# A change to a kernel

A Trainium2 kernel in Tile. Each change is traced through the code before it is run; then its result is given, and at the end why.

## The inputs

The reference program's inputs, by name, type and shape:

~~~text
x: float32 [8, 100, 1024]
ctx_2048: float32 [8, 722, 1024]
L0_attn_Wq: float32 [1024, 1024]
L0_attn_Wk: float32 [1024, 1024]
L0_attn_Wv: float32 [1024, 2048]
L0_attn_Wg: float32 [1024, 2048]
L0_attn_Wo: float32 [2048, 1024]
L0_attn_g_norm_weight: float32 [256]
L0_xattn_wq: float32 [1024, 2048]
L0_xattn_wk: float32 [1024, 512]
L0_xattn_wv: float32 [1024, 512]
L0_xattn_wo: float32 [2048, 1024]
L0_xattn_wk_ctx: float32 [1024, 512]
L0_xattn_wv_ctx: float32 [1024, 512]
L0_xattn_q_norm_w: float32 [128]
L0_xattn_k_norm_w: float32 [128]
L0_ffn_w_gate: float32 [4096, 1024]
L0_ffn_w_up: float32 [4096, 1024]
L0_ffn_w_down: float32 [1024, 4096]
~~~

## The kernel

This version passes the check below.

~~~python
import math
import concourse.bass as bass
import concourse.tile as tile
from concourse import bass_isa, mybir
from concourse.masks import make_identity
from concourse._compat import with_exitstack
F32 = mybir.dt.float32
FR = mybir.dt.float32r
AF = mybir.ActivationFunctionType
ALU = mybir.AluOpType
PSUM = bass.MemoryType.PSUM
DRAM = bass.MemoryType.DRAM
RED = bass_isa.ReduceOp
P = 128
B, T, D = 8, 100, 1024
NB = 4
N = NB * T
KT = D // P
QT = KT // 2
SC, SH = 722, 362
SN = [SH, SC - SH]
NC = 7
ORDER = (6, 5, 0, 1, 2, 3, 4)
C5 = SC - 5 * P
R6 = SC + T - 6 * P
NH1 = 8
NKV = 4
NHID = 32
GRP = 8
CUT = 5 * T
NEG = -1.0e30
LN_EXP = "natural_log_exp_and_others"
@with_exitstack
def decoder_layer(ctx, tc, xT, cT, w1, wo1, w2, wo2, wc, w3, wd, gw, qw, kw, trig, dec, mask, out):
    nc = tc.nc
    def sbuf(name, bufs, side=None):
        return tc.tile_pool(name=name, bufs=bufs, side=side, reuse_waits="tile")
    cp = ctx.enter_context(sbuf("const", 1))
    wp = ctx.enter_context(sbuf("wp", 1))
    dr = ctx.enter_context(tc.tile_pool(name="dr", bufs=1, space=DRAM))
    ps = ctx.enter_context(tc.tile_pool(name="ps", bufs=1, space=PSUM))
    banks = {"a": 3, "s": 4, "v": 1}
    def bank(tag):
        return ps.tile([P, 512], F32, tag=tag, name=tag, bufs=banks[tag])
    def f32(ap):
        return ap.bitcast(F32)
    def bt(ap):
        return ap.rearrange("p (b t) -> p b t", b=NB)
    def split(dst, src):
        split2(dst[:, 0], dst[:, 1], src)
    def split2(hi, lo, src):
        nc.scalar.copy(hi, src)
        nc.vector.tensor_tensor(lo, src, f32(hi), ALU.subtract)
    def load_w(src):
        st = wp.tile([P, KT * P], F32, tag="wst", name="wst", bufs=3)
        nc.sync.dma_start(out=st, in_=src)
        w = wp.tile([P, 2, KT * P], FR, tag="w", name="w", bufs=4)
        split(w, st)
        return w
    def load_ws(i):
        w = wp.tile([P, 2, KT * P], FR, tag="w", name="w", bufs=4)
        nc.sync.dma_start(out=f32(w), in_=f32(wcd[i]))
        return w
    def mm3(acc, lh, ll, rh, rl, start, stop):
        nc.tensor.matmul(acc, lh, rh, start=start, stop=False)
        nc.tensor.matmul(acc, lh, rl, start=False, stop=False)
        nc.tensor.matmul(acc, ll, rh, start=False, stop=stop)
    def pairs(ps):
        return ps[:, :4 * T].rearrange("p (b l t) -> p b l t", b=2, l=2)
    def mm_sum(acc, lh, ll, r):
        nc.tensor.matmul(acc, lh, r, start=True, stop=False)
        nc.tensor.matmul(acc[:, 0], ll, r[:, 0], start=False, stop=True)
    def fold(pool, dst, acc):
        n = acc.shape[0]
        t = pool.tile([P, 2, T], F32, tag="fold", name="fold")[0:n]
        nc.scalar.copy(t, acc[:, :, 1])
        nc.vector.tensor_tensor(dst, acc[:, :, 0], t, ALU.add)
    def mmw(acc, w, k, rh, rl, start, stop):
        c = slice(k * P, (k + 1) * P)
        mm3(acc, w[:, 0, c], w[:, 1, c], rh, rl, start, stop)
    turn = [0]
    def acc_tag():
        turn[0] += 1
        return "aaasss"[turn[0] % 6]
    def proj(w, z, n=N, tag="a"):
        acc = bank(tag)[:, :n]
        for k in range(KT):
            t = z[k // QT]
            mmw(acc, w, k, t[:, 0, k % QT, :n], t[:, 1, k % QT, :n], k == 0, k == KT - 1)
        return acc
    def ln_exp():
        tc.keep_in_program_order(nc.scalar.preload_act_table_set(LN_EXP))
    def inv_root(pool, ss, eps, n=N):
        r = pool.tile([P, n], F32, tag="r0", name="r0")
        nc.scalar.activation(r, ss, AF.Ln, bias=eps)
        nc.scalar.activation(r, r, AF.Exp, scale=-0.5)
        q = pool.tile([P, n], F32, tag="r1", name="r1")
        nc.scalar.activation(q, r, AF.Square)
        nc.vector.scalar_tensor_tensor(q, ss, eps, q, ALU.add, ALU.mult)
        nc.vector.scalar_tensor_tensor(q, q, 3.0, r, ALU.subtract, ALU.mult)
        return q
    def all_red(pool, x, tag, op=RED.add):
        y = pool.tile([P, N], F32, tag=tag, name=tag)
        nc.gpsimd.partition_all_reduce(y, x, P, op)
        return y
    def rope(pool, acc, cosw, sinw):
        t1 = pool.tile([P, N], F32, tag="t1", name="t1")
        t2 = pool.tile([P, N], F32, tag="t2", name="t2")
        a = bt(acc)
        h = P // 2
        nc.vector.tensor_tensor(bt(t1), a, cosw[:, None, :].to_broadcast([P, NB, T]), ALU.mult)
        nc.vector.tensor_tensor(bt(t2[0:h]), a[h:P], sinw[h:P, None, :].to_broadcast([h, NB, T]), ALU.mult)
        nc.vector.tensor_tensor(bt(t2[h:P]), a[0:h], sinw[0:h, None, :].to_broadcast([h, NB, T]), ALU.mult)
        nc.vector.tensor_tensor(t1, t1, t2, ALU.add)
        return t1
    def tokens_first(pool, acc):
        vt = pool.tile([P, N], F32, tag="vt", name="vt", bufs=1)
        nc.scalar.copy(vt, acc)
        tr = bank("s")
        for b in range(NB):
            nc.tensor.transpose(tr[0:T, b * P:(b + 1) * P], vt[:, b * T:(b + 1) * T], ident)
        return tr[0:T]
    o1d = dr.tile([NH1, P, 2, 2, 2, N], FR, name="o1d")
    qd = dr.tile([NKV, 4, P, B, 2, T], FR, name="qd")
    kd = dr.tile([NKV, P, B, 2, T], FR, name="kd")
    vd = dr.tile([NKV, T, B, 2, P], FR, name="vd")
    o2d = dr.tile([B, P, NKV, 4, 2, T], FR, name="o2d")
    zd = dr.tile([2, P, KT, N], F32, name="zd")
    zd2 = dr.tile([2, P, KT, N], F32, name="zd2")
    wcd = dr.tile([2 * NKV, P, 2, KT * P], FR, name="wcd")
    bigpool = sbuf("big", 2 * KT // QT)
    bp = bigpool.__enter__()
    def big(shape):
        return bp.tile(shape, FR, tag="big", name="big")
    ident = cp.tile([P, P], F32, name="ident")
    make_identity(nc, ident)
    onem = cp.tile([P, P], F32, name="onem")
    nc.vector.memset(onem, 1.0 / D)
    def const(v, name):
        t = cp.tile([P, 1], F32, name=name)
        nc.vector.memset(t, v)
        return t
    eps_ln = const(1e-5, "eps_ln")
    eps_o = const(256e-5, "eps_o")
    eps_k = const(128e-6, "eps_k")
    rks = []
    for i in range(2):
        rk = cp.tile([P, 6], F32, name=f"rk{i}")
        nc.vector.memset(rk, 1.0)
        rks.append(rk)
    msk = cp.tile([P, 2, T], F32, name="msk")
    wts = cp.tile([P, 4], F32, name="wts")
    gws = cp.tile([P, 2], F32, name="gws")
    kws = cp.tile([P, 1], F32, name="kws")
    tq = cp.tile([P, 2, T], F32, name="tq")
    tk = cp.tile([P, 2, T], F32, name="tk")
    def load_constants(p):
        trg = p.tile([P, 4, T], F32, name="trg", bufs=1)
        dcy = p.tile([T, NH1, T], F32, name="dcy", bufs=1)
        nc.sync.dma_start(out=trg, in_=trig)
        nc.sync.dma_start(out=dcy, in_=dec)
        nc.sync.dma_start(out=msk, in_=mask)
        nc.sync.dma_start(out=wts[:, 0:2], in_=gw)
        nc.sync.dma_start(out=wts[:, 2:3], in_=qw)
        nc.sync.dma_start(out=wts[:, 3:4], in_=kw)
        nc.vector.tensor_scalar(gws, wts[:, 0:2], -8.0, None, ALU.mult)
        nc.vector.tensor_scalar(kws, wts[:, 3:4], -0.5 * math.sqrt(P), None, ALU.mult)
        nc.vector.tensor_scalar(tq, trg[:, 2:4], wts[:, 2:3], None, ALU.mult)
        nc.vector.tensor_scalar(tk, trg[:, 2:4], wts[:, 3:4], None, ALU.mult)
        return trg, dcy
    def out_proj(half, w, load_o, res, yp, ybufs, p, zp, dst):
        og = load_o(half)
        y = yp.tile([P, KT, N], F32, tag="y", name="y", bufs=ybufs)
        s1 = p.tile([P, N], F32, tag="s1", name="s1", bufs=2)
        first = 4 if half == 0 else 1
        for ms in [range(first)] + [[m] for m in range(first, KT)]:
            accs = [bank(("aaasaaaa", "sssaaass")[half][m])[:, :N] for m in ms]
            for c in range(2):
                for m, acc in zip(ms, accs):
                    wt = load_w(w[m, c])
                    for k in range(KT):
                        kt = c * KT + k
                        rh, rl = og(kt)
                        a = acc if len(rh.shape) == 2 else bt(acc)
                        mmw(a, wt, k, rh, rl, kt == 0, kt == 2 * KT - 1)
            for m, acc in zip(ms, accs):
                rs = yp.tile([P, N], F32, tag="rs", name="rs", bufs=2)
                nc.sync.dma_start(out=rs, in_=res[half, :, m])
                nc.vector.tensor_tensor(y[:, m], acc, rs, ALU.add)
                add_up(s1, y, m)
        z = [zp.tile([P, 2, QT, N], FR, tag="z", name="z") for _ in range(2)]
        norm(y, s1, p, lambda m: dst[half, :, m], z, idle_pe=half == 1)
        return z
    def add_up(s1, y, m):
        if m > 0:
            nc.vector.tensor_tensor(s1, y[:, 0] if m == 1 else s1, y[:, m], ALU.add)
    def norm(y, s1, p, dst, z=None, idle_pe=False):
        n = y.shape[2]
        mean = bank("s")[:, :n]
        nc.tensor.matmul(mean, onem, s1, start=True, stop=True)
        var = bank("v")[:, :n]
        s2 = None
        for m in range(KT):
            nc.vector.tensor_tensor(y[:, m], y[:, m], mean, ALU.subtract)
            sq = p.tile([P, n], F32, tag="sq", name="sq", bufs=2)
            nc.scalar.activation(sq, y[:, m], AF.Square)
            if idle_pe:
                nc.tensor.matmul(var, onem, sq, start=m == 0, stop=m == KT - 1)
            elif m == 0:
                s2 = sq
            else:
                s3 = p.tile([P, n], F32, tag="s2", name="s2", bufs=2)
                nc.vector.tensor_tensor(s3, s2, sq, ALU.add)
                s2 = s3
        if not idle_pe:
            nc.tensor.matmul(var, onem, s2, start=True, stop=True)
        vs = p.tile([P, n], F32, tag="vs", name="vs")
        nc.scalar.copy(vs, var)
        r = inv_root(p, vs, eps_ln, n)
        for m in range(KT):
            nc.vector.scalar_tensor_tensor(y[:, m], y[:, m], -0.5, r, ALU.mult, ALU.mult)
            if z is not None:
                split(z[m // QT][:, :, m % QT], y[:, m])
            nc.sync.dma_start(out=dst(m), in_=y[:, m])
    with sbuf("l1", 2) as p:
        x = []
        for half in range(2):
            z = [big([P, 2, QT, N]) for _ in range(2)]
            if half == 0:
                w0 = load_w(w1[0, 0])
            for k in range(0, KT, 2):
                xs = p.tile([P, 2, N], F32, tag="xs", name="xs", bufs=4)
                nc.sync.dma_start(out=xs, in_=xT[half, :, k:k + 2])
                for i in range(2):
                    split(z[k // QT][:, :, k % QT + i], xs[:, i])
            if half == 0:
                trg, dcy = load_constants(p)
            x.append(z)
        for h in range(NH1):
            qk = [[None, None], [None, None]]
            for i in range(2):
                w = w0 if h == 0 and i == 0 else load_w(w1[h, i])
                for half in range(2):
                    t = rope(p, proj(w, x[half]), trg[:, 2 * i], trg[:, 2 * i + 1])
                    d = p.tile([P, NB, 2, T], FR, tag=f"qk{i}", name="qk")
                    split2(d[:, :, 0], d[:, :, 1], bt(t))
                    qk[i][half] = d
            v = [[None, None], [None, None]]
            for blk in range(2):
                w = load_w(w1[h, 2 + blk])
                for half in range(2):
                    tr = tokens_first(p, proj(w, x[half]))
                    vv = p.tile([T, 2, NB * P], FR, tag=f"v{blk}", name="vv")
                    split(vv, tr)
                    v[half][blk] = vv
            oo, sq = [[None, None], [None, None]], [[None, None], [None, None]]
            for half in range(2):
                q, k = qk[0][half], qk[1][half]
                pf = p.tile([T, NB, T], F32, tag="pf", name="pf")
                for b in range(0, NB, 2):
                    s = pairs(bank("v")[0:T])
                    for i in range(2):
                        mm_sum(s[:, i], k[:, b + i, 0], k[:, b + i, 1], q[:, b + i])
                    fold(p, pf[:, b:b + 2], s)
                nc.vector.tensor_tensor(pf, pf, dcy[:, h, None, :].to_broadcast([T, NB, T]), ALU.mult)
                pp = p.tile([T, NB, 2, T], FR, tag="pp", name="pp")
                split2(pp[:, :, 0], pp[:, :, 1], pf)
                for blk in range(2):
                    vv = v[half][blk]
                    ot = p.tile([P, N], F32, tag=f"ot{blk}", name="ot")
                    for b in range(0, NB, 2):
                        o = pairs(bank("s"))
                        for i in range(2):
                            e = slice((b + i) * P, (b + i + 1) * P)
                            mm_sum(o[:, i], vv[:, 0, e], vv[:, 1, e], pp[:, b + i])
                        fold(p, bt(ot)[:, b:b + 2], o)
                    s_ = p.tile([P, N], F32, tag=f"sq{blk}", name="sq")
                    nc.scalar.activation(s_, ot, AF.Square)
                    oo[half][blk] = ot
                    sq[half][blk] = s_
                nc.vector.tensor_tensor(sq[half][0], sq[half][0], sq[half][1], ALU.add)
            w = load_w(wc[h])
            nc.sync.dma_start(out=f32(wcd[h]), in_=f32(w))
            wg = [load_w(w1[h, 4 + blk]) for blk in range(2)]
            g = [[None, None], [None, None]]
            for half in range(2):
                for blk in range(2):
                    gs = p.tile([P, N], F32, tag=f"g{blk}", name="gs")
                    nc.scalar.activation(gs, proj(wg[blk], x[half]), AF.Silu)
                    g[half][blk] = gs
            ln_exp()
            for half in range(2):
                r = inv_root(p, all_red(p, sq[half][0], "ss"), eps_o)
                for blk in range(2):
                    t = oo[half][blk]
                    nc.vector.scalar_tensor_tensor(t, t, gws[:, blk:blk + 1], r, ALU.mult, ALU.mult)
                    nc.vector.tensor_tensor(t, t, g[half][blk], ALU.mult)
                    of = p.tile([P, 2, N], FR, tag="of", name="of")
                    split(of, t)
                    nc.sync.dma_start(out=f32(o1d[h, :, half, blk]), in_=f32(of))
    def load_o1(half):
        t = [big([P, 2, 2, 2, N]) for _ in range(4)]
        for h in range(NH1):
            nc.sync.dma_start(out=f32(t[h // 2][:, h % 2]), in_=f32(o1d[h, :, half]))
        return lambda k: (t[k // 4][:, k // 2 % 2, k % 2, 0], t[k // 4][:, k // 2 % 2, k % 2, 1])
    z1pool = sbuf("z1", 4)
    z1p = z1pool.__enter__()
    with sbuf("ln1", 1) as p:
        z1 = [out_proj(half, wo1, load_o1, xT, p, 2, p, z1p, zd) for half in range(2)]
    kapool = sbuf("ka", 2, "right")
    ka = kapool.__enter__()
    with sbuf("l2", 2) as p:
        for kv in range(NKV):
            for i0, i1 in ((0, 4), (4, 6)) if kv == 0 else ((0, 2), (2, 4), (4, 6)):
                ws = [load_w(w2[kv, i]) for i in range(i0, i1)]
                for half in range(2):
                    bs = slice(half * NB, (half + 1) * NB)
                    for i in range(i0, i1):
                        acc = proj(ws[i - i0], z1[half], tag=acc_tag())
                        if i == 5:
                            tr = tokens_first(p, acc).rearrange("p (b d) -> p b d", b=NB)
                            vs = p.tile([T, NB, 2, P], FR, tag="vs", name="vs", bufs=1)
                            split2(vs[:, :, 0], vs[:, :, 1], tr)
                            nc.sync.dma_start(out=f32(vd[kv, :, bs]), in_=f32(vs))
                            continue
                        sq = p.tile([P, N], F32, tag="sq", name="sq")
                        nc.scalar.activation(sq, acc, AF.Square)
                        ss = all_red(p, sq, "ss")
                        tb = tq if i < 4 else tk
                        t = rope(p, acc, tb[:, 0], tb[:, 1])
                        r = inv_root(p, ss, eps_k)
                        nc.vector.scalar_tensor_tensor(
                            t, t, -0.5 if i < 4 else -0.5 * math.sqrt(P), r, ALU.mult, ALU.mult)
                        d = p.tile([P, NB, 2, T], FR, tag="d", name="d", bufs=3)
                        split2(d[:, :, 0], d[:, :, 1], bt(t))
                        nc.sync.dma_start(out=f32(qd[kv, i, :, bs] if i < 4 else kd[kv, :, bs]), in_=f32(d))
    z1pool.__exit__(None, None, None)
    y2pool = sbuf("y2", 1)
    y2p = y2pool.__enter__()
    with sbuf("cx", 2) as p, sbuf("c1", 1) as p1:
        for b in range(B):
            cz = []
            for hf in range(2):
                n = SN[hf]
                z = [big([P, 2, QT, SH]) for _ in range(2)]
                for k in range(0, KT, 2):
                    cs = wp.tile([P, KT * P], F32, tag="wst", name="cs", bufs=3)
                    cs = cs[:, :2 * n].rearrange("p (k n) -> p k n", k=2)
                    nc.sync.dma_start(out=cs, in_=cT[b, :, k:k + 2, hf * SH:hf * SH + n])
                    split(z[k // QT][:, :, k % QT:k % QT + 2, :n], cs)
                cz.append(z)
            for kv in range(NKV):
                kall = ka.tile([P, 2, SC + T], FR, tag="kall", name="kall")
                nc.sync.dma_start(out=f32(kall[:, :, SC:]), in_=f32(kd[kv, :, b]))
                vall = p.tile([P, NC, 2, P], FR, tag="vall", name="vall")
                nc.sync.dma_start(out=f32(vall[C5:P, 5]), in_=f32(vd[kv, 0:P - C5, b]))
                nc.sync.dma_start(out=f32(vall[0:R6, 6]), in_=f32(vd[kv, P - C5:T, b]))
                q = p.tile([P, 4, 2, T], FR, tag="q", name="q")
                nc.sync.dma_start(out=f32(q).rearrange("p h l t -> p h (l t)"),
                                  in_=f32(qd[kv, :, :, b]).rearrange("h p l t -> p h (l t)"))
                wk, wv = load_ws(2 * kv), load_ws(2 * kv + 1)
                sq = ka.tile([P, SC], F32, tag="ksq", name="ksq", bufs=1)
                ss = ka.tile([P, 6 * P], F32, tag="kss", name="kss", bufs=1)
                nc.gpsimd.memset(ss[:, SC:], 1.0)
                for hf in range(2):
                    n, at = SN[hf], slice(hf * SH, hf * SH + SN[hf])
                    acc = proj(wk, cz[hf], n)
                    nc.scalar.activation(sq[:, at], acc, AF.Square)
                    nc.gpsimd.partition_all_reduce(ss[:, at], sq[:, at], P, RED.add)
                    nc.scalar.activation(kall[:, 0, at], acc, AF.Copy, scale=kws)
                    nc.vector.scalar_tensor_tensor(kall[:, 1, at], acc, kws, f32(kall[:, 0, at]), ALU.mult, ALU.subtract)
                vt = p.tile([P, SC], F32, bufs=1, tag="cvt", name="cvt")
                for hf in range(2):
                    nc.scalar.copy(vt[:, hf * SH:hf * SH + SN[hf]], proj(wv, cz[hf], SN[hf]))
                for c0, c1, rows in ((0, 3, P), (3, 5, P), (5, 6, C5)):
                    tr = bank("s")
                    for c in range(c0, c1):
                        nc.tensor.transpose(tr[0:rows, (c - c0) * P:(c - c0 + 1) * P], vt[:, c * P:c * P + rows], ident)
                    src = tr[0:rows, 0:(c1 - c0) * P].rearrange("p (c d) -> p c d", d=P)
                    split2(vall[0:rows, c0:c1, 0], vall[0:rows, c0:c1, 1], src)
                row = dr.tile([6, P], F32, tag="row", name="row", bufs=2)
                nc.sync.dma_start(out=row.rearrange("c p -> (c p)")[None, :], in_=ss[0:1])
                rr = p.tile([P, 6], F32, tag="rr", name="rr")
                with nc.allow_non_contiguous_dma("a row turned into a column"):
                    nc.sync.dma_start(out=rr, in_=row.rearrange("c p -> p c"))
                r0 = p.tile([P, 6], F32, tag="rr0", name="rr0")
                nc.scalar.activation(r0, rr, AF.Ln, bias=eps_k)
                nc.scalar.activation(r0, r0, AF.Exp, scale=-0.5)
                r1 = p.tile([P, 6], F32, tag="rr1", name="rr1")
                nc.vector.tensor_tensor(r1, r0, r0, ALU.mult)
                nc.vector.scalar_tensor_tensor(r1, rr, eps_k, r1, ALU.add, ALU.mult)
                rk = rks[kv % 2]
                nc.vector.scalar_tensor_tensor(rk[:, 0:5], r1[:, 0:5], 3.0, r0[:, 0:5], ALU.subtract, ALU.mult)
                nc.vector.scalar_tensor_tensor(rk[0:C5, 5:6], r1[0:C5, 5:6], 3.0, r0[0:C5, 5:6], ALU.subtract, ALU.mult)
                s = p1.tile([P, NC, N], F32, tag="s", name="s")
                mx = p.tile([P, N], F32, tag="mx", name="mx")
                for j, c in enumerate(ORDER):
                    rows = R6 if c == 6 else P
                    sp = bank("s")[0:rows, :N]
                    kh, kl = (kall[:, i, c * P:c * P + rows] for i in range(2))
                    mm3(sp.rearrange("p (h t) -> p h t", h=4), kh, kl, q[:, :, 0], q[:, :, 1], True, True)
                    sc = s[0:rows, j]
                    if c >= 5:
                        nc.vector.scalar_tensor_tensor(
                            bt(sc), bt(sp), rk[:, 5:6] if c == 5 else 1.0,
                            msk[0:rows, c - 5, None, :].to_broadcast([rows, 4, T]), ALU.mult, ALU.add)
                    else:
                        nc.scalar.activation(sc, sp, AF.Copy, scale=rk[:, c:c + 1])
                        nc.vector.tensor_tensor(mx, s[:, 1] if j == 2 else mx, sc, ALU.max)
                    if j == 2:
                        nc.vector.tensor_tensor(mx[0:R6], mx[0:R6], s[0:R6, 0], ALU.max)
                mb = all_red(p, mx, "mb", RED.max)
                ph = p1.tile([P, NC, N], FR, tag="ph", name="ph")
                pl = p1.tile([P, NC, N], FR, tag="pl", name="pl")
                sm = p.tile([P, N], F32, tag="mx", name="sm")
                for j0, j1, rows in ((0, 1, R6), (1, 3, P), (3, 5, P), (5, 7, P)):
                    e = s[0:rows, j0:j1]
                    nc.vector.tensor_tensor(e, e, mb[0:rows, None, :].to_broadcast([rows, j1 - j0, N]), ALU.subtract)
                    nc.scalar.activation(e, e, AF.Exp)
                    split2(ph[0:rows, j0:j1], pl[0:rows, j0:j1], e)
                    for j in range(max(j0, 2), j1):
                        nc.vector.tensor_tensor(sm, s[:, 1] if j == 2 else sm, s[:, j], ALU.add)
                    if j0 == 1:
                        nc.vector.tensor_tensor(sm[0:R6], sm[0:R6], s[0:R6, 0], ALU.add)
                sb = all_red(p, sm, "mb")
                ov = bank("v")[:, :N]
                for j, c in enumerate(ORDER):
                    rows = R6 if c == 6 else P
                    mm3(ov, vall[0:rows, c, 0], vall[0:rows, c, 1], ph[0:rows, j], pl[0:rows, j], j == 0, j == NC - 1)
                r = p.tile([P, N], F32, bufs=1, tag="r0", name="r0")
                nc.scalar.activation(r, sb, AF.Ln)
                nc.scalar.activation(r, r, AF.Exp, scale=-1.0)
                nc.vector.tensor_tensor(sb, sb, r, ALU.mult)
                nc.vector.scalar_tensor_tensor(r, sb, 2.0, r, ALU.subtract, ALU.mult)
                of = p.tile([P, N], F32, bufs=1, tag="ofs", name="ofs")
                nc.vector.scalar_tensor_tensor(of, ov, -1.0, r, ALU.mult, ALU.mult)
                oh = p.tile([P, 4, 2, T], FR, bufs=1, tag="oh", name="oh")
                split2(oh[:, :, 0], oh[:, :, 1], bt(of))
                nc.sync.dma_start(out=f32(o2d[b, :, kv]), in_=f32(oh))
    def load_o2(half):
        t = [big([P, NB, 4, 2, T]) for _ in range(NKV)]
        for g in range(NKV):
            nc.sync.dma_start(
                out=f32(t[g]).rearrange("p b h l t -> p b (h l t)"),
                in_=f32(o2d[half * NB:(half + 1) * NB, :, g]).rearrange("b p h l t -> p b (h l t)"))
        return lambda k: (t[k // 4][:, :, k % 4, 0], t[k // 4][:, :, k % 4, 1])
    kapool.__exit__(None, None, None)
    z2p = ctx.enter_context(sbuf("z2", 4, "right"))
    with sbuf("lnp2", 1) as p:
        z2 = [out_proj(half, wo2, load_o2, zd, y2p, 1, p, z2p, zd2) for half in range(2)]
    y2pool.__exit__(None, None, None)
    bigpool.__exit__(None, None, None)
    with sbuf("ff", 2) as p, sbuf("ln3", 1) as lnp:
        y2 = p.tile([P, KT, 2 * N], F32, name="y2", bufs=1)
        for gr in range(NHID // GRP):
            hid = []
            step = 2 if gr == 0 else 1
            for i0 in range(0, GRP, step):
                ws = [(load_w(w3[gr * GRP + i, 0]), load_w(w3[gr * GRP + i, 1])) for i in range(i0, i0 + step)]
                hid += [p.tile([P, 2, 2 * N], FR, tag="hd", name="hd", bufs=GRP + 1) for _ in ws]
                for half in range(2):
                    at = slice(half * N, (half + 1) * N)
                    for hd, (wg, wu) in zip(hid[-step:], ws):
                        ag, au = (proj(w, z2[half], tag=acc_tag()) for w in (wg, wu))
                        gs = p.tile([P, N], F32, tag="gs", name="gs")
                        nc.scalar.activation(gs, ag, AF.Silu)
                        nc.vector.tensor_tensor(gs, gs, au, ALU.mult)
                        split(hd[:, :, at], gs)
            last = gr == NHID // GRP - 1
            if last:
                ln_exp()
            parts = [(0, N), (N, 2 * N)]
            for part in ([[(0, CUT)], [(CUT, 2 * N)]] if last else [parts]):
                s1 = lnp.tile([P, part[0][1] - part[0][0]], F32, tag="s1", name="s1", bufs=2) if last else None
                for m in range(KT):
                    w = load_w(wd[gr, m])
                    for a, e in part:
                        acc = bank(acc_tag())[:, :e - a]
                        for k in range(GRP):
                            mmw(acc, w, k, hid[k][:, 0, a:e], hid[k][:, 1, a:e], k == 0, k == GRP - 1)
                        y = y2[:, m, a:e]
                        rs = y
                        if gr == 0:
                            rs = p.tile([P, N], F32, tag="rs", name="rs")
                            nc.sync.dma_start(out=rs, in_=zd2[a // N, :, m])
                        nc.vector.tensor_tensor(y, rs, acc, ALU.add)
                        if last:
                            add_up(s1, y2[:, :, a:e], m)
                if last:
                    norm(y2[:, :, a:e], s1, lnp, lambda m: out[:, m, a:e], idle_pe=a > 0)
def _chunks(w, n):
    import numpy as np
    K, M = w.shape
    a = w.reshape(K // (n * P), n, P, M // P, P)
    return np.ascontiguousarray(a.transpose(3, 0, 2, 1, 4)).reshape(M // P, K // (n * P), P, n * P)
def _constants():
    import numpy as np
    inv = 1.0 / 10000.0 ** (np.arange(0, P, 2, dtype=np.float32) / np.float32(P))
    fr = np.arange(T, dtype=np.float32)[:, None] * inv.astype(np.float32)[None, :]
    cos, sin = np.cos(fr).T, np.sin(fr).T
    c = np.concatenate([cos, cos], 0)
    s = np.concatenate([sin, -sin], 0)
    sc = np.float32(P ** -0.5)
    trig = np.stack([c * sc, s * sc, c, s], 1).astype(np.float32)
    gamma = 1.0 - np.exp2(-5.0 - np.arange(NH1, dtype=np.float64))
    i = np.arange(T)
    diff = i[None, :] - i[:, None]
    d = np.where(diff[None] >= 0, np.exp2(np.log2(gamma)[:, None, None] * np.maximum(diff, 0)[None]), 0.0)
    dec = np.ascontiguousarray(d.transpose(1, 0, 2)).astype(np.float32)
    own = np.where(diff < 0, np.float32(NEG), np.float32(0.0)).astype(np.float32)
    mask = np.zeros((P, 2, T), np.float32)
    mask[C5:, 0] = own[:P - C5]
    mask[:R6, 1] = own[P - C5:]
    return trig, dec, mask
def kernel(**inputs):
    import numpy as np
    import concourse.bacc as bacc
    from concourse.bass_utils import run_bass_kernel_spmd as run
    a = {k: np.asarray(v) for k, v in inputs.items()}
    xT = a["x"].reshape(2, N, KT, P).transpose(0, 3, 2, 1)
    cT = a["ctx_2048"].reshape(B, SC, KT, P).transpose(0, 3, 2, 1)
    q, k, v, g = (_chunks(a["L0_attn_W" + c], KT)[:, 0] for c in "qkvg")
    w1 = np.concatenate([q[:, None], k[:, None], v.reshape(NH1, 2, P, -1), g.reshape(NH1, 2, P, -1)], 1)
    wo1 = _chunks(a["L0_attn_Wo"], KT)
    q, k, v = (_chunks(a["L0_xattn_w" + c], KT)[:, 0] for c in "qkv")
    w2 = np.concatenate([q.reshape(NKV, 4, P, -1), k[:, None], v[:, None]], 1)
    wo2 = _chunks(a["L0_xattn_wo"], KT)
    k, v = (_chunks(a["L0_xattn_w%s_ctx" % c], KT)[:, 0] for c in "kv")
    wc = np.stack([k, v], 1).reshape(2 * NKV, P, -1)
    g, u = (_chunks(a["L0_ffn_w_" + c].T, KT)[:, 0] for c in ("gate", "up"))
    w3 = np.stack([g, u], 1)
    wd = _chunks(a["L0_ffn_w_down"].T, GRP).transpose(1, 0, 2, 3)
    gw = a["L0_attn_g_norm_weight"].reshape(2, P).T
    qw = a["L0_xattn_q_norm_w"].reshape(P, 1)
    kw = a["L0_xattn_k_norm_w"].reshape(P, 1)
    trig, dec, mask = _constants()
    ins = dict(xT=xT, cT=cT, w1=w1, wo1=wo1, w2=w2, wo2=wo2, wc=wc, w3=w3, wd=wd, gw=gw, qw=qw, kw=kw,
               trig=trig, dec=dec, mask=mask)
    nc = bacc.Bacc("TRN2", target_bir_lowering=False, num_devices=1)
    arrays, args = {}, []
    for name, arr in ins.items():
        arr = np.ascontiguousarray(arr)
        arrays["in_" + name] = arr
        args.append(nc.dram_tensor("in_" + name, arr.shape, mybir.dt.from_np(arr.dtype), kind="ExternalInput").ap())
    args.append(nc.dram_tensor("out_y", (P, KT, 2 * N), F32, kind="ExternalOutput").ap())
    with tile.TileContext(nc, schedule_with_timeline_sim=True) as tc:
        decoder_layer(tc, *args)
    r = run(nc, [arrays], core_ids=[0])
    y = np.asarray(r.results[0]["out_y"])
    return np.ascontiguousarray(y.reshape(P, KT, B, T).transpose(2, 3, 1, 0)).reshape(B, T, D)
~~~

## The check

Each version is built for the chip and then run in the instruction-level simulator with its race detector on. The run must end, and the outputs must be finite and agree with the reference within bounds. A version can fail by a data race, a semaphore race, a deadlock, NaN or inf, wrong values, a read of memory that it has not written, or a refusal by the build. The simulator fills memory that was never written with NaN and refuses most reads of bytes that still belong to an earlier tile. Tile gives a tile its slot at its first write; tiles of one tag take their slots in the order in which the code first writes them, while other ready work may be reordered; a deadlock over slots is found when the kernel is built. The race detector takes semaphore waits and drains, with what follows from them, as order. Queue order serves between TensorE's matmuls and transposes, except in the row-tile case below; on another engine it does not order a compute instruction's write after an earlier compute instruction's read, whatever the distance. It also counts as data races, when nothing orders them, two engines on one PSUM bank and 32-partition quadrant, reads included; two matmuls from different row tiles of one tiling mode into one bank and quadrant; and two Pool instructions in which different Q7 cores both read or both write the same 16 partitions, the cores being counted from each operand's start partition. A wait on an engine's compute instruction covers its earlier compute instructions. Most reads of SBUF or PSUM bytes last written under another tensor's name are refused, padding included.

## Change 1, to the kernel above

~~~diff
--- before.py
+++ after.py
@@ -26,7 +26,7 @@
 NH1 = 8
 NKV = 4
 NHID = 32
-GRP = 8
+GRP = 4
 CUT = 5 * T
 NEG = -1.0e30
 LN_EXP = "natural_log_exp_and_others"
@@ -168,7 +168,7 @@
         nc.vector.tensor_scalar(tq, trg[:, 2:4], wts[:, 2:3], None, ALU.mult)
         nc.vector.tensor_scalar(tk, trg[:, 2:4], wts[:, 3:4], None, ALU.mult)
         return trg, dcy
-    def out_proj(half, w, load_o, res, yp, ybufs, p, zp, dst):
+    def out_proj(half, w, load_o, res, yp, ybufs, p, make_z, dst, after=None):
         og = load_o(half)
         y = yp.tile([P, KT, N], F32, tag="y", name="y", bufs=ybufs)
         s1 = p.tile([P, N], F32, tag="s1", name="s1", bufs=2)
@@ -188,8 +188,10 @@
                 nc.sync.dma_start(out=rs, in_=res[half, :, m])
                 nc.vector.tensor_tensor(y[:, m], acc, rs, ALU.add)
                 add_up(s1, y, m)
-        z = [zp.tile([P, 2, QT, N], FR, tag="z", name="z") for _ in range(2)]
+        z = make_z(half)
         norm(y, s1, p, lambda m: dst[half, :, m], z, idle_pe=half == 1)
+        if after is not None:
+            after(half, y)
         return z
     def add_up(s1, y, m):
         if m > 0:
@@ -306,7 +308,8 @@
     z1pool = sbuf("z1", 4)
     z1p = z1pool.__enter__()
     with sbuf("ln1", 1) as p:
-        z1 = [out_proj(half, wo1, load_o1, xT, p, 2, p, z1p, zd) for half in range(2)]
+        z1 = [out_proj(half, wo1, load_o1, xT, p, 2, p, lambda _: [z1p.tile([P, 2, QT, N], FR, tag="z", name="z")
+                                                                 for _ in range(2)], zd) for half in range(2)]
     kapool = sbuf("ka", 2, "right")
     ka = kapool.__enter__()
     with sbuf("l2", 2) as p:
@@ -445,49 +448,157 @@
                 in_=f32(o2d[half * NB:(half + 1) * NB, :, g]).rearrange("b p h l t -> p b (h l t)"))
         return lambda k: (t[k // 4][:, :, k % 4, 0], t[k // 4][:, :, k % 4, 1])
     kapool.__exit__(None, None, None)
-    z2p = ctx.enter_context(sbuf("z2", 4, "right"))
+    fp = ctx.enter_context(sbuf("fp", 1, "right"))
+    z2pool = sbuf("z2", 1, "right")
+    z2p = z2pool.__enter__()
+    zb = {}
+    def z_tile(name):
+        return z2p.tile([P, 2, QT, N], FR, tag=name, name=name)
+    def temp(bufs=8):
+        return fp.tile([P, N], F32, tag="s", name="s", bufs=bufs)
+    zz = fp.tile([P, 2, 2, QT, N], FR, tag="y2", name="zz")
+    def make_z2(half):
+        if half == 0:
+            return [z_tile("b11"), zz[:, 0]]
+        return [zz[:, 1], z_tile("b22")]
+    def mix(dst, pairs):
+        for j, (a, b, op) in enumerate(pairs):
+            if not isinstance(a, bass.AP):
+                rs = y2p.tile([P, N], F32, tag="rs", name="rs", bufs=2)
+                nc.sync.dma_start(out=rs, in_=zd2[0, :, a])
+                a = rs
+            t = y2p.tile([P, N], F32, tag="mix", name="mix")
+            nc.vector.tensor_tensor(t, a, b, op)
+            split(dst[:, :, j], t)
+    def after2(half, y):
+        if half == 0:
+            zb["b21-b11"] = z_tile("b21-b11")
+            mix(zb["b21-b11"], [(y[:, QT + j], y[:, j], ALU.subtract) for j in range(QT)])
+            return
+        js = range(QT)
+        for name, pairs in (("b11+b22", [(j, y[:, QT + j], ALU.add) for j in js]),
+                            ("b12-b22", [(y[:, j], y[:, QT + j], ALU.subtract) for j in js]),
+                            ("b21+b22", [(QT + j, y[:, QT + j], ALU.add) for j in js]),
+                            ("b11+b12", [(j, y[:, j], ALU.add) for j in js])):
+            zb[name] = big([P, 2, QT, N])
+            mix(zb[name], pairs)
     with sbuf("lnp2", 1) as p:
-        z2 = [out_proj(half, wo2, load_o2, zd, y2p, 1, p, z2p, zd2) for half in range(2)]
+        z2 = [out_proj(half, wo2, load_o2, zd, y2p, 1, p, make_z2, zd2, after2) for half in range(2)]
+    zb["b11"], zb["b22"] = z2[0][0], z2[1][1]
     y2pool.__exit__(None, None, None)
+    ring = [0]
+    def next_bank():
+        ring[0] += 1
+        return bank("aaassssv"[ring[0] % 8])[:, :N]
+    H = QT * P
+    def load_raw(src):
+        st = wp.tile([P, KT * P], F32, tag="wst", name="wst", bufs=3)
+        nc.sync.dma_start(out=st, in_=src)
+        return st
+    def seven(p, i, part):
+        r0, r1 = load_raw(w3[i, part]), load_raw(w3[i + 1, part])
+        a11, a12, a21, a22 = r0[:, :H], r0[:, H:], r1[:, :H], r1[:, H:]
+        def w_pair(*ops):
+            w = wp.tile([P, 2, KT * P], FR, tag="w", name="w", bufs=4)
+            for c, (x, y, op, keep) in enumerate(ops):
+                t = x
+                if y is not None:
+                    t = x if not keep else p.tile([P, H], F32, tag="as", name="as")
+                    nc.vector.tensor_tensor(t, x, y, op)
+                e = slice(c * H, (c + 1) * H)
+                split2(w[:, 0, e], w[:, 1, e], t)
+            return w
+        t0 = w_pair((a21, a22, ALU.add, True), (a22, None, None, True))
+        t1 = w_pair((a11, a22, ALU.add, True), (a11, None, None, True))
+        t2 = w_pair((a12, a22, ALU.subtract, True), (a21, a11, ALU.subtract, False))
+        t3 = w_pair((a11, a12, ALU.add, False))
+        def prod(w, c, z):
+            acc = next_bank()
+            for k in range(QT):
+                e = slice(c * H + k * P, c * H + (k + 1) * P)
+                mm3(acc, w[:, 0, e], w[:, 1, e], zb[z][:, 0, k], zb[z][:, 1, k], k == 0, k == QT - 1)
+            return acc
+        def copied(acc):
+            t = temp()
+            nc.scalar.copy(t, acc)
+            return t
+        def add(t, x, y, op=ALU.add):
+            nc.vector.tensor_tensor(t, x, y, op)
+        s2 = copied(prod(t0, 0, "b11"))
+        s4 = copied(prod(t0, 1, "b21-b11"))
+        add(s2, s2, s4)
+        s1 = copied(prod(t1, 0, "b11+b22"))
+        add(s1, s1, s4)
+        add(s4, s1, s2, ALU.subtract)
+        s3 = copied(prod(t1, 1, "b12-b22"))
+        add(s4, s4, s3)
+        add(s1, s1, prod(t2, 0, "b21+b22"))
+        add(s4, s4, prod(t2, 1, "b11+b12"))
+        m5 = prod(t3, 0, "b22")
+        add(s1, s1, m5, ALU.subtract)
+        add(s3, s3, m5)
+        return s1, s3, s2, s4
+    with sbuf("ff", 1) as p:
+        def new_hid():
+            return [p.tile([P, 2, 2 * N], FR, tag="hd", name="hd", bufs=GRP) for _ in range(2)]
+        def gate(i):
+            g = seven(p, i, 0)
+            for t in g:
+                nc.scalar.activation(t, t, AF.Silu)
+            return g
+        def hidden(i, g):
+            u = seven(p, i, 1)
+            hid = new_hid()
+            for n, (a, b) in enumerate(zip(g, u)):
+                nc.vector.tensor_tensor(a, a, b, ALU.mult)
+                split(hid[n // 2][:, :, n % 2 * N:(n % 2 + 1) * N], a)
+            return hid
+        def down(gr, hid, a, e, s1=None):
+            for m in range(0, KT, 2):
+                w = load_w(wd[gr, m // 2])
+                for i in range(2):
+                    for a0 in range(a, e, CUT if s1 is not None else N):
+                        e0 = min(e, a0 + (CUT if s1 is not None else N))
+                        acc = bank(acc_tag())[:, :e0 - a0]
+                        for k in range(GRP):
+                            mmw(acc, w, i * GRP + k, hid[k][:, 0, a0:e0], hid[k][:, 1, a0:e0], k == 0, k == GRP - 1)
+                        y = y2[:, m + i, a0:e0]
+                        nc.vector.tensor_tensor(y, y, acc, ALU.add)
+                    if s1 is not None:
+                        add_up(s1, y2[:, :, a:e], m + i)
+        ws = [[load_w(w3[i, part]) for part in range(2)] for i in range(2)]
+        hid = None
+        for half in range(2):
+            gs = []
+            for i in range(2):
+                ag, au = (proj(w, z2[half], tag=acc_tag()) for w in ws[i])
+                t = temp()
+                nc.scalar.activation(t, ag, AF.Silu)
+                nc.vector.tensor_tensor(t, t, au, ALU.mult)
+                gs.append(t)
+            hid = hid or new_hid()
+            for i in range(2):
+                split(hid[i][:, :, half * N:(half + 1) * N], gs[i])
+        y2 = fp.tile([P, KT, 2 * N], F32, tag="y2", name="y2")
+        for half in range(2):
+            nc.sync.dma_start(out=y2[:, :, half * N:(half + 1) * N], in_=zd2[half])
+        g = gate(2)
+        hid += hidden(2, g)
+        for gr in range(NHID // GRP - 1):
+            i = (gr + 1) * GRP
+            g = gate(i)
+            down(gr, hid, 0, 2 * N)
+            hid = hidden(i, g)
+            g = gate(i + 2)
+            hid += hidden(i + 2, g)
+        z2pool.__exit__(None, None, None)
+        ln_exp()
+        with sbuf("ln3", 1, "right") as lnp:
+            for a, e in ((0, CUT), (CUT, 2 * N)):
+                s1 = lnp.tile([P, e - a], F32, tag="s1", name="s1", bufs=2)
+                down(NHID // GRP - 1, hid, a, e, s1)
+                norm(y2[:, :, a:e], s1, lnp, lambda m: out[:, m, a:e], idle_pe=a > 0)
     bigpool.__exit__(None, None, None)
-    with sbuf("ff", 2) as p, sbuf("ln3", 1) as lnp:
-        y2 = p.tile([P, KT, 2 * N], F32, name="y2", bufs=1)
-        for gr in range(NHID // GRP):
-            hid = []
-            step = 2 if gr == 0 else 1
-            for i0 in range(0, GRP, step):
-                ws = [(load_w(w3[gr * GRP + i, 0]), load_w(w3[gr * GRP + i, 1])) for i in range(i0, i0 + step)]
-                hid += [p.tile([P, 2, 2 * N], FR, tag="hd", name="hd", bufs=GRP + 1) for _ in ws]
-                for half in range(2):
-                    at = slice(half * N, (half + 1) * N)
-                    for hd, (wg, wu) in zip(hid[-step:], ws):
-                        ag, au = (proj(w, z2[half], tag=acc_tag()) for w in (wg, wu))
-                        gs = p.tile([P, N], F32, tag="gs", name="gs")
-                        nc.scalar.activation(gs, ag, AF.Silu)
-                        nc.vector.tensor_tensor(gs, gs, au, ALU.mult)
-                        split(hd[:, :, at], gs)
-            last = gr == NHID // GRP - 1
-            if last:
-                ln_exp()
-            parts = [(0, N), (N, 2 * N)]
-            for part in ([[(0, CUT)], [(CUT, 2 * N)]] if last else [parts]):
-                s1 = lnp.tile([P, part[0][1] - part[0][0]], F32, tag="s1", name="s1", bufs=2) if last else None
-                for m in range(KT):
-                    w = load_w(wd[gr, m])
-                    for a, e in part:
-                        acc = bank(acc_tag())[:, :e - a]
-                        for k in range(GRP):
-                            mmw(acc, w, k, hid[k][:, 0, a:e], hid[k][:, 1, a:e], k == 0, k == GRP - 1)
-                        y = y2[:, m, a:e]
-                        rs = y
-                        if gr == 0:
-                            rs = p.tile([P, N], F32, tag="rs", name="rs")
-                            nc.sync.dma_start(out=rs, in_=zd2[a // N, :, m])
-                        nc.vector.tensor_tensor(y, rs, acc, ALU.add)
-                        if last:
-                            add_up(s1, y2[:, :, a:e], m)
-                if last:
-                    norm(y2[:, :, a:e], s1, lnp, lambda m: out[:, m, a:e], idle_pe=a > 0)
 def _chunks(w, n):
     import numpy as np
     K, M = w.shape
@@ -530,6 +641,7 @@
     g, u = (_chunks(a["L0_ffn_w_" + c].T, KT)[:, 0] for c in ("gate", "up"))
     w3 = np.stack([g, u], 1)
     wd = _chunks(a["L0_ffn_w_down"].T, GRP).transpose(1, 0, 2, 3)
+    wd = wd.reshape(NHID // GRP, KT // 2, 2, P, GRP * P).transpose(0, 1, 3, 2, 4).reshape(-1, KT // 2, P, KT * P)
     gw = a["L0_attn_g_norm_weight"].reshape(2, P).T
     qw = a["L0_xattn_q_norm_w"].reshape(P, 1)
     kw = a["L0_xattn_k_norm_w"].reshape(P, 1)
~~~

### Trace

**Step 1: inventory, in diff order.**
- `GRP` goes from 8 to 4. It sets the hidden chunks per group, the `hd` buffers, the `wd` chunking and the number of groups (8).
- `out_proj` takes `make_z` and `after`. The z1 call passes a lambda making the same `z` tiles.
- Pool `fp` (right, bufs 1) has tag `s` (8 bufs) and tag `y2` (`zz`, later `y2`). Pool `z2` (right) has `b11`, `b22`, `b21-b11`.
- `mix` and `after2` use `y2p` tags `rs` and `mix`, reads of `zd2`, and four `big` tiles.
- `next_bank`, `load_raw` and `seven` use tags `a`, `s`, `v`, `wst`, `w`, `as`.
- `gate`, `hidden` and `down` use `hd`, `y2`, and pool `ln3` on the right. `bigpool` now exits at the end. The old FFN loop is removed.
- The host reshapes `wd`.

**Step 2: `wd` layout.** `_chunks(w_down.T, 4)` on 4096×1024 gives [8 m, 8 gr, 128, 512], then [gr, m, P, 512]. The reshape gives [8, 4, 2, P, 512], transposed to [8, 4, P, 2, 512], then [8, 4, P, 1024]. `load_w(wd[gr, m // 2])` expects `KT * P` = 1024 columns. `mmw` uses index `i * GRP + k`: for i=1, k=3 it is 7, columns 896:1024, which is chunk 3 of block m+1. The layout agrees.

**Step 3: the algebra of `seven`.** `_chunks` with n=8 puts k-block k at columns 128k, so `r0[:, :H]` with H=512 is the first K half. Products: M2=(a21+a22)b11, M4=a22(b21-b11), M1=(a11+a22)(b11+b22), M3=a11(b12-b22), M7=(a12-a22)(b21+b22), M6=(a21-a11)(b11+b12), M5=(a11+a12)b22.
- s2 = M2+M4 = C21.
- s1 = M1+M4, then s4 = s1-s2 = M1-M2, +M3, +M6 = C22.
- s1 +M7-M5 = C11. s3 = M3+M5 = C12.

The return order `s1, s3, s2, s4` under `hid[n // 2]`, half `n % 2`, is C11, C12, C21, C22. Correct.

**Step 4: do in-place sums destroy an operand still needed?** `(a21, a11, SUBTRACT, False)` overwrites a21, whose earlier use was t0. `(a11, a12, ADD, False)` overwrites a11 after t1 and t2 used it. No later line reads either original. In t0, `a22` with `y=None` is only split. `t3` fills only columns 0:512, and `prod(t3, 0, "b22")` reads e from 0 to 512. No unwritten half is read.

**Step 5: the B sums.** `norm` leaves y normalized, splits it, and sends it to `zd2`. `z2[0]` = [b11, zz[:,0]] and `z2[1]` = [zz[:,1], b22], so zz holds b21 and b12. After half 0, `y[:, QT+j] - y[:, j]` is b21-b11. After half 1, an integer `a` loads `zd2[0, :, a]`: j for b11, QT+j for b21. These bytes were written by half 0's `dst(m)` DMAs, a dependency on a DRAM tile that Tile tracks. y slices are APs, so `isinstance(a, bass.AP)` separates the cases. Each `zb` tile gets j=0..3, both halves of the split, hence is fully written. Every name used by `prod` has an entry; b11 and b22 are added after the loop.

**Step 6: does y's single buffer lose data?** Half 1's first `y[:, 0]` write comes after `after2(0)` in program order. The release covers the `mix` reads and DMA reads, so it waits for them.

**Step 7: slot order.** For each tag, check that the tile displaced has its last reader earlier in code.
- `big`: four `zb` tiles displace half 1's `load_o2` tiles, whose last reads are matmuls before `norm`.
- `y2`: zz is last read by `proj(w, z2[half])`; the `y2` DMA comes after both halves. `zb` never holds zz.
- `s`, 8 slots: gs takes 0-3, gate(2) 4-7, hidden(2) 8-11 displacing 0-3, which were already split. gate(4) 12-15 displaces tiles consumed in `hidden(2)`. Later, g (4) and u (4) make exactly 8 live.
- `w`, 4 slots: t0..t3 are exactly four, and the preceding weights are consumed before. `down` adds one at a time.
- `wst`, 3 slots: r0 and r1 live; the next pair takes the third slot and then the first that r0 or r1 frees.
- `hd`, 4 slots: at gr=0 `gate(4)`, then `down(0)`, then `hidden(4)` displaces tiles that `down(0)` read. `gate(6)` follows. At gr=6, i=28, the last pair is 30, 31.
- `mix`, `as`: one slot, used up by `split` before the next write.

No circular wait forms.

**Step 8: PSUM.** `"aaassssv"` takes 3 `a`, 4 `s`, 1 `v` per eight, matching the banks. Each product is read before seven more are outstanding by code order. `m5` is read twice, both before its release. Output is 400 fp32, and 500 for CUT, within the 512 of a bank. Start is at k=0 and stop at k=3, one group per bank. Same-bank accesses of two engines are ordered by Tile within a tensor, and live tiles do not share a bank.

**Step 9: `down` ranges.** Normal call: a0 = 0, 400. Last calls: (0, 500) gives one piece of 500; (500, 800) one piece of 300. `add_up` sees the finished `y2` row once per m. `s1` is [P, 500] or [P, 300], matching `y.shape[2]`. The residual arrives by `zd2[half]` into y2 before the first add, replacing the old `rs` loads. hid order is chunks 4gr..4gr+3.

**Step 10: space, in bytes per partition.** const 3680, wp 12288+32768=45056, big 51200: 99936. In lnp2: y2 pool 12800+3200+1600=17600, lnp2 14400, fp 12800+25600=38400, z2 38400. Total 208736 against about 208 KiB; about 4,100 remain. The cx phase grows by the 1600 of `mix`: 99936+17600+19168+36640+33600 = 206944. FFN: 99936 + 2048+25600 + 76800 = 204384. At the end ln3's 18144 takes the place of z2's 38400. All fit.

**Step 11: pool nesting.** Left: big, y2 (exited), ff. Right: fp, z2 (exited), ln3. Each side is last-in, first-out, and z1/ka in the passing code already crossed sides. b11 and the other z2 tiles are last read in the final `hidden`, before `z2pool.__exit__`.

**Step 12: operands and precision.** DVE takes at most one PSUM input: in `add(s1, s1, prod(...))`, s1 is in SBUF. `copied` reads PSUM on ScalarE into fp32 SBUF. Two SBUF inputs start at partition 0, so no quadrant conflict arises. Products keep the three-term hi/lo split, and sums are fp32 before splitting; one Strassen level enlarges rounding only by a small factor. `ln_exp()` stands after the last Silu.

**Step 13: weighing.** No step produced a fault. The riskiest new access is `y2` taking zz's slot; it is closed by both `proj(w, z2[half])` loops standing before the y2 DMA and `zb` naming none of zz. Remaining doubt lies in the margin of about 4,100 bytes and the numeric bound. The forecast is that this version passes.

Verdict before the run: it passes the check (chance of passing: 86 in 100).

### Result

The version passed the check.

## Why change 1 passed

A near version deadlocked:

~~~text
DeadlockException: Deadlock detected!
Tile y2_18401 (needed by I-18402, InstDMACopy from kernel.py::588) is waiting for a slot of tag 'y2' (without tag= or offset=, a tile's tag is its name) of pool 'fp' (bufs=1); all of that tag's slots are held by zz_16862.
Tile rs_18072 (needed by I-18080, InstDMACopy from kernel.py::476) is waiting for a slot of tag 'rs' (without tag= or offset=, a tile's tag is its name) of pool 'y2' (bufs=2); all of that tag's slots are held by rs_18070, rs_18071.
[cut]
~~~

From that version to this one (the hunks that bear on the fault; 2 others are left out):

~~~diff
--- before.py
+++ after.py
@@ -464,5 +464,9 @@
     def mix(dst, pairs):
         for j, (a, b, op) in enumerate(pairs):
-            t = temp()
+            if not isinstance(a, bass.AP):
+                rs = y2p.tile([P, N], F32, tag="rs", name="rs", bufs=2)
+                nc.sync.dma_start(out=rs, in_=zd2[0, :, a])
+                a = rs
+            t = y2p.tile([P, N], F32, tag="mix", name="mix")
             nc.vector.tensor_tensor(t, a, b, op)
             split(dst[:, :, j], t)
@@ -472,12 +476,9 @@
             mix(zb["b21-b11"], [(y[:, QT + j], y[:, j], ALU.subtract) for j in range(QT)])
             return
-        y1 = [y2p.tile([P, N], F32, tag="rs", name="rs", bufs=2) for _ in range(KT)]
-        for m in range(KT):
-            nc.sync.dma_start(out=y1[m], in_=zd2[0, :, m])
         js = range(QT)
-        for name, pairs in (("b11+b22", [(y1[j], y[:, QT + j], ALU.add) for j in js]),
+        for name, pairs in (("b11+b22", [(j, y[:, QT + j], ALU.add) for j in js]),
                             ("b12-b22", [(y[:, j], y[:, QT + j], ALU.subtract) for j in js]),
-                            ("b21+b22", [(y1[QT + j], y[:, QT + j], ALU.add) for j in js]),
-                            ("b11+b12", [(y1[j], y[:, j], ALU.add) for j in js])):
+                            ("b21+b22", [(QT + j, y[:, QT + j], ALU.add) for j in js]),
+                            ("b11+b12", [(j, y[:, j], ALU.add) for j in js])):
             zb[name] = big([P, 2, QT, N])
             mix(zb[name], pairs)
~~~

The easiest place to break was the reload of half 0's rows, which three of the four sums need. Tag `rs` of pool `y2` has two slots. In this version `mix` creates the `rs` tile, fills it from `zd2[0, :, a]` and reads it in the very next `tensor_tensor`; nothing reads it later. A third `rs` therefore only needs the first one's single read, which stands earlier in the code. Rows 0 to 3 are simply loaded twice, for `"b11+b22"` and for `"b11+b12"`.

The near version loaded eight `y1` tiles up front through those two slots. `y1[0]` and `y1[1]` are read again by `(y1[j], y[:, j], ALU.add)` in the last sum, so neither is released before it. `"b11+b22"` needs `y1[2]` before that. The message says this: `rs_18072` waits while `rs_18070` and `rs_18071` hold the slots. The wait of `y2_18401` for `zz_16862` is likely downstream: `zz` is released only after the later `proj` reads.

The deciding rule is in the message and the code: a slot frees after its tile's last access, here a read, and not every tile that holds a slot of the tag may have a last reader that depends on the tile waiting for a slot or on work behind it. `zz` passes the same test, because `proj(w, z2[half])` for both halves precedes the DMA into `y2`, and no `zb` entry uses it.

The trace in hindsight. The forecast was right. Step 7 holds the rule that decides it. The recount gives 208736 bytes with about 4,100 left, 206944 in the cx phase, 204384 in the FFN, 18144 for `ln3`, and last pair 30, 31. Step 7 says "For each tag" but lists no `rs`, the tag on which the near version died; step 5 only notes that an integer `a` is loaded and never counts its two slots. The pass settles the margin, the numeric bound and the absence of a slot cycle for the check; the chip was not run.

To carry over. When a change loads a list of tiles of one tag ahead of their uses, compare the number of tiles with `bufs` and find each tile's last reader: if the last read of every tile that holds a slot comes after the first need of a tile beyond `bufs` and depends on that tile or on work behind it, the slots deadlock.
